# Reordering the software pipeline over node groups between the first and second edge passes: the transpose and multiply orders, the three engine loops that follow them, and how Gelu is signalled

A Trainium2 kernel in raw Bass, reviewed for correctness before it was run.

## The reference

~~~python
import numpy as np
import jax
import jax.numpy as jnp
def _softmax(x, axis=-1):
    return jax.nn.softmax(x, axis=axis)
def _gelu(x):
    return jax.nn.gelu(x, approximate=True)
def _silu(x):
    return jax.nn.silu(x)
def _sigmoid(x):
    return jax.nn.sigmoid(x)
def _layernorm(x, axis=-1, eps=1e-05):
    m = jnp.mean(x, axis=axis, keepdims=True)
    v = jnp.var(x, axis=axis, keepdims=True)
    return (x - m) / jnp.sqrt(v + eps)
def _scatter_add(tgt, idx, src, axis=0):
    return tgt.at[idx].add(src)
def _segment_sum(src, seg, n):
    return jax.ops.segment_sum(src, seg, n)
kernel_name = 'mk_gnn_preln_d4_gnn_r8_3bf275'
def setup_inputs(seed: int=0):
    np.random.seed(seed)
    _w = jnp.asarray
    def _rec_inputs():
        import jax
        import jax.numpy as jnp
        _gk = jax.random.key(seed)
        x = -0.0005121 + 1.001 * jax.random.normal(jax.random.fold_in(_gk, 1), (6250, 64), jnp.float32)
        src = jax.random.randint(jax.random.fold_in(_gk, 2), (200000,), 0, 6250, jnp.int32)
        dst = jax.random.randint(jax.random.fold_in(_gk, 3), (200000,), 0, 6250, jnp.int32)
        _o = jnp.argsort(dst, stable=True)
        src = src[_o]
        dst = dst[_o]
        edge_type_8 = jax.random.randint(jax.random.fold_in(_gk, 13), (200000,), 0, 8, jnp.int32)
        edge_weight = jax.random.uniform(jax.random.fold_in(_gk, 14), (200000,), jnp.float32, 0.0, 1)
        return (x, src, dst, edge_type_8, edge_weight)
    x, src, dst, edge_type_8, edge_weight = _rec_inputs()
    def _L0_gnn_setup():
        import jax, jax.numpy as jnp
        import numpy as np
        N_NODES = 6250
        key = jax.random.key(seed)
        k = jax.random.split(key, 7)
        N, E, D = (N_NODES, 100000, 64)
        x = jax.random.normal(k[0], (N, D), dtype=jnp.float32)
        edge_src = jax.random.randint(k[1], (E,), 0, N, dtype=jnp.int32)
        edge_dst = jax.random.randint(k[2], (E,), 0, N, dtype=jnp.int32)
        s1 = 1.0 / np.sqrt(D)
        w1 = jax.random.uniform(k[3], (D, D), jnp.float32, -s1, s1)
        b1 = jax.random.uniform(k[4], (D,), jnp.float32, -s1, s1)
        w2 = jax.random.uniform(k[5], (D, D), jnp.float32, -s1, s1)
        b2 = jax.random.uniform(k[6], (D,), jnp.float32, -s1, s1)
        return {'x': x, 'edge_src': edge_src, 'edge_dst': edge_dst, 'w1': w1, 'b1': b1, 'w2': w2, 'b2': b2}
    _L0_gnn_all = _L0_gnn_setup()
    _L0_gnn_in = {k: v for k, v in _L0_gnn_all.items() if k in ('w1', 'b1', 'w2', 'b2')}
    del _L0_gnn_all
    def _L1_gnn_setup():
        import jax, jax.numpy as jnp
        import numpy as np
        N_NODES = 12500
        N_EDGES = 200000
        IN_CH = 64
        OUT_CH = 64
        key = jax.random.key(seed)
        k1, k2, k3, k4 = jax.random.split(key, 4)
        x = jax.random.normal(k1, (N_NODES, IN_CH), dtype=jnp.float32)
        edge_index = jax.random.randint(k2, (2, N_EDGES), 0, N_NODES, dtype=jnp.int64)
        W1 = jax.random.normal(k3, (2 * IN_CH, OUT_CH), dtype=jnp.float32) * (1.0 / np.sqrt(2 * IN_CH))
        b1 = jnp.zeros((OUT_CH,), dtype=jnp.float32)
        W2 = jax.random.normal(k4, (OUT_CH, OUT_CH), dtype=jnp.float32) * (1.0 / np.sqrt(OUT_CH))
        b2 = jnp.zeros((OUT_CH,), dtype=jnp.float32)
        return {'x': x, 'edge_index': edge_index, 'W1': W1, 'b1': b1, 'W2': W2, 'b2': b2}
    _L1_gnn_all = _L1_gnn_setup()
    _L1_gnn_in = {k: v for k, v in _L1_gnn_all.items() if k in ('W1', 'b1', 'W2', 'b2')}
    del _L1_gnn_all
    def _L2_gnn_setup():
        import jax, jax.numpy as jnp
        import numpy as np
        N_NODES = 6250
        N_EDGES = 100000
        D_IN = 64
        D_OUT = 64
        key = jax.random.key(seed)
        ks = jax.random.split(key, 8)
        feat = jax.random.normal(ks[0], (N_NODES, D_IN), dtype=jnp.float32)
        weight = jax.random.uniform(ks[1], (N_EDGES,), dtype=jnp.float32)
        W_self = jax.random.normal(ks[2], (D_OUT, D_IN), dtype=jnp.float32) * 0.1
        b_self = jax.random.normal(ks[3], (D_OUT,), dtype=jnp.float32) * 0.1
        W_neigh = jax.random.normal(ks[4], (D_OUT, D_IN), dtype=jnp.float32) * 0.1
        b_neigh = jax.random.normal(ks[5], (D_OUT,), dtype=jnp.float32) * 0.1
        src = jax.random.randint(ks[6], (N_EDGES,), 0, N_NODES, dtype=jnp.int64)
        dst = jax.random.randint(ks[7], (N_EDGES,), 0, N_NODES, dtype=jnp.int64)
        return {'feat': feat, 'weight': weight, 'W_self': W_self, 'b_self': b_self, 'W_neigh': W_neigh, 'b_neigh': b_neigh, 'src': src, 'dst': dst}
    _L2_gnn_all = _L2_gnn_setup()
    _L2_gnn_in = {k: v for k, v in _L2_gnn_all.items() if k in ('W_self', 'b_self', 'W_neigh', 'b_neigh')}
    del _L2_gnn_all
    def _L3_gnn_setup():
        import jax, jax.numpy as jnp
        import numpy as np
        N_NODES = 6250
        N_EDGES = 100000
        D_IN, D_HID, D_OUT = (64, 64, 64)
        N_REL, N_BASES = (8, 4)
        def _per_edge_inv_deg(dst, edge_type, n_nodes, n_rel):
            deg = jnp.zeros((n_rel, n_nodes), jnp.float32).at[edge_type, dst].add(1.0)
            return 1.0 / jnp.maximum(deg[edge_type, dst], 1.0)
        def _rgcn_conv(x, src, dst, edge_type, inv_deg, basis, comp, root, bias):
            n_nodes = x.shape[0]
            xs = x[src]
            c = comp[edge_type]
            m = c[:, 0:1] * (xs @ basis[0])
            for b in range(1, basis.shape[0]):
                m = m + c[:, b:b + 1] * (xs @ basis[b])
            agg = jax.ops.segment_sum(m * inv_deg[:, None], dst, num_segments=n_nodes)
            return agg + x @ root + bias
        key = jax.random.key(seed)
        ks = jax.random.split(key, 12)
        x = jax.random.normal(ks[0], (N_NODES, D_IN), dtype=jnp.float32)
        src = jax.random.randint(ks[1], (N_EDGES,), 0, N_NODES)
        dst = jax.random.randint(ks[2], (N_EDGES,), 0, N_NODES)
        edge_index = jnp.stack([src, dst]).astype(jnp.int64)
        edge_type = jax.random.randint(ks[3], (N_EDGES,), 0, N_REL).astype(jnp.int64)
        s = 0.1
        return {'x': x, 'edge_index': edge_index, 'edge_type': edge_type, 'basis1': jax.random.normal(ks[4], (N_BASES, D_IN, D_HID), jnp.float32) * s, 'comp1': jax.random.normal(ks[5], (N_REL, N_BASES), jnp.float32) * s, 'root1': jax.random.normal(ks[6], (D_IN, D_HID), jnp.float32) * s, 'bias1': jnp.zeros((D_HID,), jnp.float32), 'basis2': jax.random.normal(ks[7], (N_BASES, D_HID, D_OUT), jnp.float32) * s, 'comp2': jax.random.normal(ks[8], (N_REL, N_BASES), jnp.float32) * s, 'root2': jax.random.normal(ks[9], (D_HID, D_OUT), jnp.float32) * s, 'bias2': jnp.zeros((D_OUT,), jnp.float32)}
    _L3_gnn_all = _L3_gnn_setup()
    _L3_gnn_in = {k: v for k, v in _L3_gnn_all.items() if k in ('basis1', 'comp1', 'root1', 'bias1', 'basis2', 'comp2', 'root2', 'bias2')}
    del _L3_gnn_all
    return {'x': x, 'src': src, 'dst': dst, 'edge_type_8': edge_type_8, 'edge_weight': edge_weight, 'L0_gnn_w1': _L0_gnn_in['w1'], 'L0_gnn_b1': _L0_gnn_in['b1'], 'L0_gnn_w2': _L0_gnn_in['w2'], 'L0_gnn_b2': _L0_gnn_in['b2'], 'L1_gnn_W1': _L1_gnn_in['W1'], 'L1_gnn_b1': _L1_gnn_in['b1'], 'L1_gnn_W2': _L1_gnn_in['W2'], 'L1_gnn_b2': _L1_gnn_in['b2'], 'L2_gnn_W_self': _L2_gnn_in['W_self'], 'L2_gnn_b_self': _L2_gnn_in['b_self'], 'L2_gnn_W_neigh': _L2_gnn_in['W_neigh'], 'L2_gnn_b_neigh': _L2_gnn_in['b_neigh'], 'L3_gnn_basis1': _L3_gnn_in['basis1'], 'L3_gnn_comp1': _L3_gnn_in['comp1'], 'L3_gnn_root1': _L3_gnn_in['root1'], 'L3_gnn_bias1': _L3_gnn_in['bias1'], 'L3_gnn_basis2': _L3_gnn_in['basis2'], 'L3_gnn_comp2': _L3_gnn_in['comp2'], 'L3_gnn_root2': _L3_gnn_in['root2'], 'L3_gnn_bias2': _L3_gnn_in['bias2']}
def reference(x, src, dst, edge_type_8, edge_weight, L0_gnn_w1, L0_gnn_b1, L0_gnn_w2, L0_gnn_b2, L1_gnn_W1, L1_gnn_b1, L1_gnn_W2, L1_gnn_b2, L2_gnn_W_self, L2_gnn_b_self, L2_gnn_W_neigh, L2_gnn_b_neigh, L3_gnn_basis1, L3_gnn_comp1, L3_gnn_root1, L3_gnn_bias1, L3_gnn_basis2, L3_gnn_comp2, L3_gnn_root2, L3_gnn_bias2):
    import jax
    import jax.numpy as jnp
    def _L0_gnn_ref(x, edge_src, edge_dst, w1, b1, w2, b2):
        import jax, jax.numpy as jnp
        import numpy as np
        N_NODES = 6250
        N = N_NODES
        ones = jnp.ones(edge_src.shape[0], dtype=jnp.float32)
        out_deg = jax.ops.segment_sum(ones, edge_src, num_segments=N)
        in_deg = jax.ops.segment_sum(ones, edge_dst, num_segments=N)
        prod = out_deg[edge_src] * in_deg[edge_dst]
        prod = jnp.where(prod == 0, 1.0, prod)
        norm = jax.lax.rsqrt(prod)
        msg = x[edge_src] * norm[:, None]
        agg = jax.ops.segment_sum(msg, edge_dst, num_segments=N)
        h = jnp.einsum('nd,dh->nh', agg, w1) + b1
        h = jax.nn.gelu(h, approximate=False)
        out = jnp.einsum('nh,hd->nd', h, w2) + b2
        return out
    def _L1_gnn_ref(x, edge_index, W1, b1, W2, b2):
        import jax, jax.numpy as jnp
        import numpy as np
        N_NODES = 12500
        N_EDGES = 200000
        IN_CH = 64
        OUT_CH = 64
        src = edge_index[0]
        dst = edge_index[1]
        xi = x[dst]
        xj = x[src]
        h = jnp.concatenate([xi, xj - xi], axis=-1)
        h = jax.nn.relu(h @ W1 + b1)
        h = jax.nn.relu(h @ W2 + b2)
        out = jax.ops.segment_max(h, dst, num_segments=x.shape[0])
        return jnp.where(jnp.isfinite(out), out, jnp.zeros_like(out))
    def _L2_gnn_ref(feat, weight, W_self, b_self, W_neigh, b_neigh, src, dst):
        import jax, jax.numpy as jnp
        import numpy as np
        N_NODES = 6250
        N_EDGES = 100000
        D_IN = 64
        D_OUT = 64
        n = feat.shape[0]
        msg = feat[src] * weight[:, None]
        neigh_sum = jax.ops.segment_sum(msg, dst, num_segments=n)
        deg = jax.ops.segment_sum(jnp.ones_like(weight), dst, num_segments=n)
        h_neigh = neigh_sum / jnp.maximum(deg, 1.0)[:, None]
        rst = feat @ W_self.T + b_self + (h_neigh @ W_neigh.T + b_neigh)
        return rst
    def _L3_gnn_ref(x, edge_index, edge_type, basis1, comp1, root1, bias1, basis2, comp2, root2, bias2):
        import jax, jax.numpy as jnp
        import numpy as np
        N_NODES = 6250
        N_EDGES = 100000
        D_IN, D_HID, D_OUT = (64, 64, 64)
        N_REL, N_BASES = (8, 4)
        def _per_edge_inv_deg(dst, edge_type, n_nodes, n_rel):
            deg = jnp.zeros((n_rel, n_nodes), jnp.float32).at[edge_type, dst].add(1.0)
            return 1.0 / jnp.maximum(deg[edge_type, dst], 1.0)
        def _rgcn_conv(x, src, dst, edge_type, inv_deg, basis, comp, root, bias):
            n_nodes = x.shape[0]
            xs = x[src]
            c = comp[edge_type]
            m = c[:, 0:1] * (xs @ basis[0])
            for b in range(1, basis.shape[0]):
                m = m + c[:, b:b + 1] * (xs @ basis[b])
            agg = jax.ops.segment_sum(m * inv_deg[:, None], dst, num_segments=n_nodes)
            return agg + x @ root + bias
        src, dst = (edge_index[0], edge_index[1])
        inv_deg = _per_edge_inv_deg(dst, edge_type, x.shape[0], comp1.shape[0])
        h = _rgcn_conv(x, src, dst, edge_type, inv_deg, basis1, comp1, root1, bias1)
        h = jax.nn.relu(h)
        return _rgcn_conv(h, src, dst, edge_type, inv_deg, basis2, comp2, root2, bias2)
    edge_index = jnp.stack([src, dst])
    h = jnp.maximum(_layernorm(x, axis=-1), 0.0)
    x = x + _L0_gnn_ref(h, src, dst, L0_gnn_w1, L0_gnn_b1, L0_gnn_w2, L0_gnn_b2)
    h = jnp.maximum(_layernorm(x, axis=-1), 0.0)
    x = x + _L1_gnn_ref(h, edge_index, L1_gnn_W1, L1_gnn_b1, L1_gnn_W2, L1_gnn_b2)
    h = jnp.maximum(_layernorm(x, axis=-1), 0.0)
    x = x + _L2_gnn_ref(h, edge_weight, L2_gnn_W_self, L2_gnn_b_self, L2_gnn_W_neigh, L2_gnn_b_neigh, src, dst)
    h = jnp.maximum(_layernorm(x, axis=-1), 0.0)
    x = x + _L3_gnn_ref(h, edge_index, edge_type_8, L3_gnn_basis1, L3_gnn_comp1, L3_gnn_root1, L3_gnn_bias1, L3_gnn_basis2, L3_gnn_comp2, L3_gnn_root2, L3_gnn_bias2)
    return x
_drawn_inputs = setup_inputs
def setup_inputs(seed=0):
    import zlib
    import numpy as np
    out = dict(_drawn_inputs(seed))
    spreads = {'L1_gnn_b1': (0.0, 0.1),
     'L1_gnn_b2': (0.0, 0.1),
     'L3_gnn_bias1': (0.0, 0.1),
     'L3_gnn_bias2': (0.0, 0.1)}
    factors = {'L0_gnn_b1': 2.982}
    for name, (base, spread) in spreads.items():
        noise = np.random.default_rng([zlib.crc32(name.encode()), seed]).standard_normal(out[name].shape)
        drawn = base * np.exp(spread * noise) if base else spread * noise
        out[name] = jnp.asarray(drawn.astype(out[name].dtype))
    for name, factor in factors.items():
        out[name] = (out[name] * factor).astype(out[name].dtype)
    return out
~~~

## The kernel before

This version passed the check below.

Parts that the change does not touch are left out, as marked.

~~~python
import concourse.bass as bass
from concourse import mybir
from contextlib import ExitStack
N = 6250
E = 200000
D = 64
T = 8
NB = 4
P = 128
J = 50
NPAD = P * J
ST = 2
GH = 2
G = ST * GH
SH = P * GH
SC = ST * SH
K = 4
NI = -(-E // (SC * K))
NS = NI * K
EP = NS * SC
EH = EP // ST
NCH = NS * G
AW = D + T
JG = 10
NG = J // JG
HB = 16
NHB = NCH // HB
PEEL = 2
EPS = 1e-5
ROUND = 1.5 * 2.0 ** 23
def gnn_kernel(nc, x, src, dst, typ, wgt, dst_row, prev_row, typ_row,
# ... lines 32 to 36 left out
    ALU = mybir.AluOpType
    ACT = mybir.ActivationFunctionType
    AX = mybir.AxisListType
    tab = nc.dram_tensor("node_table", [NPAD, D], f32).ap()
    ytab = nc.dram_tensor("typed_table", [NPAD * T, D], f32).ap()
    spread = nc.dram_tensor("spread_table", [EP + NPAD, AW], f32).ap()
    scans = nc.dram_tensor("scan_rows", [EP, D], f32).ap()
    flags_d = nc.dram_tensor("keep_and_type_rows", [2, EP], bf16).ap()
    with ExitStack() as ctx:
        def sb(name, shape, dt=f32):
            return ctx.enter_context(nc.sbuf_tensor(name, shape, dt))
        def sem(name):
            return ctx.enter_context(nc.semaphore(name))
# ... lines 50 to 85 left out
        ones = sb("ones", [P, J])
        bd = {n: sb(f"bd_{n}", [P, P]) for n in ("g1", "g2", "ea", "eb", "sf", "ng", "r1", "r2", "w2")}
        bias = {n: sb(f"bias_{n}", [P, D]) for n in ("g1", "g2", "ea", "sf", "ng", "r1", "r2")}
        eb2 = sb("eb2", [P, 1])
        wz = [sb(f"wz{n}", [P, 2, T * D]) for n in range(2)]
# ... lines 91 to 122 left out
        ps = ctx.enter_context(nc.psum_tensor("ps", [P, 8 * 512], f32))
# ... lines 124 to 153 left out
        s_scan = sem("superchunks_scanned")
        s_back = sem("scans_transposed_back")
        s_evac = sem("scan_rows_evacuated")
        s_dump = [sem(f"scan_rows_dumped{k}") for k in range(K)]
        s_keep = [sem(f"keep_loaded{h}") for h in range(K // 2)]
        s_axe = [sem(f"spread_rows_loaded{h}") for h in range(K // 2)]
        s_axc = sem("spread_rows_split")
        s_cross = sem("crossing_rows_masked")
        s_crs = sem("crossing_rows_summed")
        s_mid = sem("middle_row_loaded")
        s_fil = sem("target_rows_filled")
        s_hsum = sem("edge_hidden_summed")
        s_tpr = sem("type_products_made")
        s_relu = sem("edge_hidden_rectified")
        s_mlp = sem("edge_mlp_multiplied")
        s_zed = sem("edge_mlp_rectified")
        s_wsum = sem("inverse_counts_summed")
        s_wev = sem("inverse_counts_kept")
        s_lin = sem("node_features_ready")
        s_lt = sem("node_groups_transposed")
        s_lc = sem("node_transposes_copied")
        s_lm = sem("node_groups_multiplied")
        s_le = sem("node_products_read")
        s_ym = sem("typed_columns_multiplied")
        s_ya = sem("typed_columns_read")
        s_yd = [sem(f"typed_rows_written{k}") for k in range(2)]
        s_sq = sem("sqrt_input_ready")
        s_rt = sem("sqrt_done")
        s_iota = sem("first_iotas_made")
        s_cen = sem("gpsimd_chain")
        s_gi = sem("gelu_input_ready")
        s_go = sem("gelu_done")
        s_go_pool = sem("gathers_begun")
        s_go_pe = sem("products_begun")
        s_go_sp = sem("flag_loads_begun")
        s_fin = sem("result_ready")
        s_out = sem("result_written")
        MLP = 1
        PADDED = [s for s in range(NS - K, NS) if EH + s * SH >= E]
        NPASS = 5
        idx_tab = [src_i, src_i, src_i, srct_i, srct_i]
        wgt_tab = [None, None, wgt_s, inv_s, inv_s]
        IDXF = NS + K
        ORDER_T, ORDER_M = [], []
        for t in range(NG + 2):
            for name, g in (("g2", t - 1), ("ab", t - 2), ("g1", t)):
                if 0 <= g < NG:
                    ORDER_T.append((name, g))
                    ORDER_M += [("ea", g), ("eb", g)] if name == "ab" else [(name, g)]
        ORDER_T += [("sf", g) for g in range(NG)]
        ORDER_M += [("sf", g) for g in range(NG)]
        for t in range(NG + 1):
            if t > 0:
                ORDER_T.append(("y0", t - 1))
            if t < NG:
                ORDER_T.append(("ng", t))
                ORDER_M.append(("ng", t))
            if t > 0:
                ORDER_M.append(("y0", t - 1))
        for name in ("r1", "y1", "r2"):
            ORDER_T += [(name, g) for g in range(NG)]
            ORDER_M += [(name, g) for g in range(NG)]
        BY_VECTOR = [key for key in ORDER_T if key[0] != "g2"]
        PLAIN = [key for key in ORDER_M if key[0] not in ("y0", "y1")]
        def product_slot(key):
            return 3 if key[0] in ("ng", "r1", "r2") else 2 + PLAIN.index(key) % 2
        def slot_read(key):
            before = [n for n, other in enumerate(PLAIN[:PLAIN.index(key)]) if product_slot(other) == product_slot(key)]
            return before[-1] + 1 if before else 0
        def features_used(c):
            if c < 2:
                return 0
            name, g = ORDER_T[c - 2]
            return ORDER_M.index(("eb" if name == "ab" else name, g)) + 1
        def plain_until(name):
            return max(n for n, key in enumerate(PLAIN) if key[0] == name) + 1
        def since(eng, semaphore, value):
            if not isinstance(value, int) or value > 0:
                eng.wait_ge(semaphore, value)
        def steps(eng, count, per, body, lag=0, tail=0):
            for i in range(PEEL):
                for k in range(per):
                    body(per * i + k, i, k, lambda n, s=per * i + k: s >= n)
            with eng.Fori(PEEL, count - tail) as i:
                for k in range(per):
                    body(i * per + k, i, k, lambda n: True)
            for i in range(count - tail, count):
                for k in range(per):
                    body(per * i + k, i, k, lambda n: True)
            for k in range(lag):
                body(per * count + k, count, k, lambda n, k=k: n > k)
        def is_at(s, unit):
            return isinstance(s, int) and s == unit
# ... lines 247 to 253 left out
        zero_parts = -(-zero_rows // zero_per)
        n_w = 2 * len(bd) + len(bias) + 2 + 6 + 1
        block = ctx.enter_context(nc.Block())
        @block.sync
        def _(sp):
# ... lines 259 to 268 left out
            sp.wait_ge(s_zs, 1)
            for n, (w, b) in {"g1": (gcn_w1, gcn_b1), "g2": (gcn_w2, gcn_b2),
                              "ea": (edge_w1[0:D, :], edge_b1), "eb": (edge_w1[D:2 * D, :], None),
                              "sf": (self_wT, self_b), "ng": (neigh_wT, neigh_b),
# ... lines 273 to 275 left out
                if b is not None:
                    sp.dma_start(bias[n][:, :], b[None, :].to_broadcast([P, D])).then_inc(s_w, 16)
            for h in range(ST):
                sp.dma_start(eb2[D * h:D * h + D, :], edge_b2[:, None]).then_inc(s_w, 16)
# ... lines 280 to 284 left out
            sp.wait_ge(s_rowd, 32)
            def table(q, rows, parts):
                for g in range(parts):
                    c = slice(g * J // parts, (g + 1) * J // parts)
                    sp.wait_ge(s_tabrdy, 1 + (q - 1) * NG + g + 1 if q else 1)
                    sp.dma_start(tab.rearrange("(p j) d -> p j d", j=J)[:, c, :], rows[:, c, :]).then_inc(s_tab, 16)
            def typed_table(m):
                rows = ytab.rearrange("(p j t) d -> p j (t d)", j=J, t=T)
                for y in range(J // 5):
                    c = 5 * y + 5
                    sp.wait_ge(s_ya, m * J + c)
                    sp.dma_start(rows[:, 5 * y:c, :], ysl[:, y % 2, :, :]).then_inc(s_yd[y % 2], 16)
            def load_flags(q, s, h):
                n_rows = 2 if q == MLP else 1
# ... lines 299 to 302 left out
            def load_spread(s, h):
                for n in range(ST):
                    rows = spread[bass.ds(n * EH + s * SH, 2 * SH), :]
                    sp.dma_start(axe[:, 2 * h:2 * h + 2, n, :, :].rearrange("p k g d -> p k (g d)"),
                                 rows.rearrange("(k p g) d -> p k (g d)", k=2, g=GH)).then_inc(s_axe[h], 16)
            def edge_pass(q):
                if q == MLP:
# ... lines 310 to 344 left out
            for g in range(NG):
                c = slice(g * JG, g * JG + JG)
                sp.wait_ge(s_fin, g + 1)
                sp.dma_start(out.rearrange("(p j) d -> p j d", j=J)[:, c, :], ws[0:N // J, c, :]).then_inc(s_out, 16)
            for h in range(K // 2):
                sp.wait_ge(s_keep[h], 32 * NI * NPASS)
            sp.wait_ge(s_out, 16 * NG)
        @block.gpsimd
        def _(pool):
# ... lines 354 to 377 left out
            def follow(ins):
                passed[0] += 1
                ins.then_inc(s_cen, 1)
                pool.wait_ge(s_cen, passed[0])
            def sums(rows, result):
                w = D // 2
                while w:
# ... lines 385 to 390 left out
            follow(nc.gpsimd.tensor_tensor(hs[:, :, :], xs[:, :, :], st[2][:, :].unsqueeze(2).to_broadcast([P, J, D]),
                                           ALU.subtract))
            follow(nc.gpsimd.tensor_tensor(ws[:, :, :], hs[:, :, :], hs[:, :, :], ALU.mult))
            sums(ws, st[0][:, :])
            nc.gpsimd.tensor_scalar(st[0][:, :], st[0][:, :], 1.0 / D, EPS, ALU.mult, ALU.add).then_inc(s_sq, 1)
            def edge_pass(q):
# ... lines 397 to 402 left out
                def step(s, i, k, live):
                    pool.wait_ge(s_idx, q * IDXF + s + 1)
                    since(pool, s_turn, q * NS + s - (K - 1))
                    pool.sem_inc(s_go_pool, 1)
                    for g in range(G):
                        if any(is_at(s, unit) for unit in PADDED) and g % ST == ST - 1:
# ... lines 409 to 417 left out
                for j in range(J):
                    nc.gpsimd.indirect_dma_start(es[:, j, :], None, scans[:, :],
                                                 bass.IndirectOffsetOnAxis(ap=end_i[:, j:j + 1], axis=0)
                                                 ).then_inc(s_ends[j // JG], 16)
# ... lines 422 to 431 left out
        def _(act):
            act.wait_ge(s_zs, 1)
            act.wait_ge(s_edge, 16)
            act.wait_ge(s_x, 16)
            for z in range(zero_parts):
                r = min(zero_per, zero_rows - z * zero_per)
                act.dma_start(spread[z * zero_per:z * zero_per + r, :].rearrange("(p r) d -> p (r d)", p=P),
                              zero[:, 0:r // P * AW]).then_inc(s_zero, 16)
            roots = [0]
            def root(c=slice(0, J)):
                roots[0] += 1
                act.wait_ge(s_sq, roots[0])
                nc.scalar.activation(st[1][:, c], st[0][:, c], ACT.Sqrt).then_inc(s_rt, 1)
            def keep_transposed(name, g):
                c = ORDER_T.index((name, g))
                act.wait_ge(s_lt, c + 1)
                since(act, s_lm, features_used(c))
                nc.scalar.copy(tsl[:, c % 2, :], wide(c % 2)).then_inc(s_lc, 1)
            def typed(m, g, some=range(JG)):
                for j in range(g * JG + some[0], g * JG + some[-1] + 1):
                    act.wait_ge(s_ym, m * J + j + 1)
                    y = j // 5
                    since(act, s_yd[y % 2], 16 * (m * NG + y // 2))
                    nc.scalar.copy(ysl[:, y % 2, j % 5, :], bank(4 + j % 2)).then_inc(s_ya, 1)
            def group(g):
                return slice(g * JG, g * JG + JG)
            def edge_pass(q):
                lag = 3 if q == MLP else 1
                def step(s, i, k, live):
                    b = k % 2
                    if q == MLP and live(0):
                        act.wait_ge(s_axe[k // 2], 32 * (i + 1))
                        since(act, s_turn, q * NS + s - 1)
                        for to, first in ((axf, 0), (axl, T)):
                            last = nc.scalar.copy(to[:, b, :, :, :].rearrange("p g t d -> p t g d"),
                                                  axe[:, k, :, :, first:first + D])
                        last.then_inc(s_axc, 1)
                    if q == MLP and live(1):
                        act.wait_ge(s_hsum, s)
                        nc.scalar.activation(hsm[:, 1 - b, :], hsm[:, 1 - b, :], ACT.Relu).then_inc(s_relu, 1)
                    if q == MLP and live(2):
                        act.wait_ge(s_mlp, s - 1)
                        since(act, s_scan, q * NS + s - 3)
                        nc.scalar.activation(zed[:, b, :], bank(6, SH), ACT.Relu,
                                             bias=eb2[:, 0:1]).then_inc(s_zed, 1)
                        act.wait_ge(s_wsum, s - 1)
                        nc.scalar.copy(inv_s[:, bass.ds((s - 2) * G, G)], bank(7, G)).then_inc(s_wev, 1)
                    if live(lag):
                        i1, k1 = lagged(i, k, lag)
                        act.wait_ge(s_back, q * NS + s - lag + 1)
                        since(act, s_dump[k1], 16 * (q * NI + i1))
                        nc.scalar.copy(dmp[:, k1, :, :, :],
                                       bank(2 + k1 % 2, G * D).rearrange("p (g t d) -> p t g d", g=GH, t=ST)
                                       ).then_inc(s_evac, 1)
                steps(act, NI, K, step, lag)
            root()
            root()
            act.wait_ge(s_w, 16 * n_w)
            edge_pass(0)
            root()
            for t in range(NG + 2):
                if 0 <= t - 1 < NG:
                    keep_transposed("g2", t - 1)
                if 0 <= t - 2 < NG:
                    keep_transposed("ab", t - 2)
                if 0 <= t - 1 < NG:
                    root(group(t - 1))
                if t < NG:
                    keep_transposed("g1", t)
                    act.wait_ge(s_gi, t + 1)
                    nc.scalar.activation(hs[:, group(t), :], hs[:, group(t), :], ACT.Gelu).then_inc(s_go, 1)
            edge_pass(1)
            for g in range(NG):
                root(group(g))
            for g in range(NG):
                keep_transposed("sf", g)
            edge_pass(2)
            for t in range(NG + 1):
                if t > 0:
                    keep_transposed("y0", t - 1)
                if t < NG:
                    keep_transposed("ng", t)
                if t > 0:
                    typed(0, t - 1, range(JG // 2))
                if t < NG:
                    root(group(t))
                if t > 0:
                    typed(0, t - 1, range(JG // 2, JG))
            for g in range(NG):
                keep_transposed("r1", g)
            edge_pass(3)
            for g in range(NG):
                keep_transposed("y1", g)
                typed(1, g)
            for g in range(NG):
                keep_transposed("r2", g)
            edge_pass(4)
            act.wait_ge(s_zero, 16 * zero_parts)
        @block.vector
        def _(dve):
            v = nc.vector
# ... lines 533 to 539 left out
            def rsqrt(result, c=slice(0, J)):
                roots[0] += 1
                dve.wait_ge(s_rt, roots[0])
                link(v.reciprocal(result, st[1][:, c]))
            def cols(a, w=J):
                return a.unsqueeze(2).to_broadcast([P, w, D])
            def rows(a, n=J):
                return a[:, :].unsqueeze(1).to_broadcast([P, n, D])
            def group(g):
                return slice(g * JG, g * JG + JG)
            def centre(c):
                link(v.tensor_reduce(out=st[0][:, c], in_=xs[:, c, :], axis=AX.X, op=ALU.add))
                link(v.tensor_scalar(st[2][:, c], st[0][:, c], 1.0 / D, None, ALU.mult))
                link(v.tensor_tensor(hs[:, c, :], xs[:, c, :], cols(st[2][:, c], JG), ALU.subtract))
                link(v.tensor_tensor(ws[:, c, :], hs[:, c, :], hs[:, c, :], ALU.mult))
                link(v.tensor_reduce(out=st[0][:, c], in_=ws[:, c, :], axis=AX.X, op=ALU.add))
                root_input(v.tensor_scalar(st[0][:, c], st[0][:, c], 1.0 / D, EPS, ALU.mult, ALU.add))
            def norm(c):
                rsqrt(st[2][:, c], c)
                return v.scalar_tensor_tensor(out=hs[:, c, :], in0=hs[:, c, :], scalar=0.0,
                                              in1=cols(st[2][:, c], JG), op0=ALU.max, op1=ALU.mult)
            def product(name, g, write):
                key = (name, g)
                dve.wait_ge(s_lm, ORDER_M.index(key) + 1)
                write(group(g), wide(product_slot(key)).rearrange("p (j d) -> p j d", d=D)).then_inc(s_le, 1)
            def products(name, write):
                for g in range(NG):
                    product(name, g, write)
                dve.wait_ge(s_le, plain_until(name))
            def end_rows(q, g):
                c = group(g)
                dve.wait_ge(s_mid, 16 * (q + 1))
                link(v.tensor_tensor(share[:, :, :], rows(mid, JG), cols(cross[:, c], JG), ALU.mult))
                dve.wait_ge(s_ends[g], 16 * JG * (q + 1))
                link(v.tensor_tensor(es[:, c, :], es[:, c, :], share[:, :, :], ALU.max if q == MLP else ALU.add))
            def split(f, q, r):
                link(v.tensor_scalar(q, f, 1.0 / J, -(J - 1) / (2.0 * J), ALU.mult, ALU.add))
# ... lines 577 to 601 left out
            link(v.tensor_tensor(odeg[:, :], odeg[:, :], st[2][:, :], ALU.mult))
            v.scalar_tensor_tensor(out=ws[:, :, :], in0=hs[:, :, :], scalar=0.0, in1=cols(odeg[:, :]),
                                   op0=ALU.max, op1=ALU.mult).then_inc(s_tabrdy, 1)
            def fill_index(q):
# ... lines 606 to 685 left out
                        v.tensor_tensor_scan(scn[:, 1 - b, :], keep[:, k1, :], values,
                                             scn[:, b, SH - 1:SH], ALU.mult, op).then_inc(s_scan, 1)
                steps(dve, NI, K, step, 1, tail=1)
            edge_pass(0)
            dve.wait_ge(s_cc, NS)
            link(v.tensor_copy(cnt[:, :, :].rearrange("p j t -> p (j t)"), bank(4, J * T)))
            link(v.tensor_reduce(out=deg[:, :], in_=cnt[:, :, :], axis=AX.X, op=ALU.add))
            v.tensor_tensor_scan(csum[:, :], ones[:, :], deg[:, :], 0.0, ALU.mult, ALU.add).then_inc(s_tot, 1)
            link(v.tensor_scalar(dmask[:, :], deg[:, :], 1.0, None, ALU.min))
            dve.wait_ge(s_pre, 1)
            link(v.tensor_copy(pre[:, :], bank(6, 1)))
            link(v.tensor_scalar(csum[:, :], csum[:, :], pre[:, 0:1], None, ALU.add))
            v.tensor_scalar(end_i[:, :], csum[:, :], -1.0, 0.0, ALU.add, ALU.max).then_inc(s_endi, 1)
            link(v.tensor_tensor(st[2][:, :], csum[:, :], deg[:, :], ALU.subtract))
            link(v.tensor_tensor(st[2][:, :], st[2][:, :], nid[:, :], ALU.subtract))
            link(v.tensor_tensor(st[2][:, :], st[2][:, :], dmask[:, :], ALU.mult))
            link(v.tensor_tensor(start_i[:, :], st[2][:, :], nid[:, :], ALU.add))
            link(v.tensor_tensor(cross[:, :], csum[:, :], deg[:, :], ALU.subtract))
            link(v.tensor_scalar(cross[:, :], cross[:, :], float(EH), None, ALU.is_lt))
            link(v.scalar_tensor_tensor(out=cross[:, :], in0=csum[:, :], scalar=float(EH), in1=cross[:, :],
                                        op0=ALU.is_gt, op1=ALU.mult))
            root_input(v.tensor_scalar(st[0][:, :], deg[:, :], 1.0, None, ALU.max))
            rsqrt(gcnf[:, :])
            link(v.tensor_tensor(gcnf[:, :], gcnf[:, :], dmask[:, :], ALU.mult))
            link(v.reciprocal(meanf[:, :], st[0][:, :]))
            link(v.tensor_tensor(meanf[:, :], meanf[:, :], dmask[:, :], ALU.mult))
            link(v.tensor_scalar(cnt[:, :, :], cnt[:, :, :], 1.0, None, ALU.max))
            link(v.reciprocal(ax[:, :, D:AW], cnt[:, :, :]))
            link(v.tensor_tensor(xs[:, :, :], xs[:, :, :], rows(bias["g2"]), ALU.add))
            for t in range(NG + 2):
                if 0 <= t - 2 < NG:
                    norm(group(t - 2)).then_inc(s_lin, 1)
                if 0 <= t - 1 < NG:
                    c = group(t - 1)
                    product("g2", t - 1, lambda c, o: v.tensor_tensor(xs[:, c, :], o, xs[:, c, :], ALU.add))
                    dve.wait_ge(s_le, PLAIN.index(("g2", t - 1)) + 1)
                    centre(c)
                if 0 <= t - 2 < NG:
                    product("ea", t - 2, lambda c, o: v.tensor_tensor(ax[:, c, 0:D], o, rows(bias["ea"], JG), ALU.add))
                    product("eb", t - 2, lambda c, o: v.tensor_copy(ws[:, c, :], o))
                    dve.wait_ge(s_le, PLAIN.index(("eb", t - 2)) + 1)
                    dve.sem_inc(s_sprd, 1)
                    dve.sem_inc(s_tabrdy, 1)
                if t < NG:
                    c = group(t)
                    end_rows(0, t)
                    v.tensor_tensor(ws[:, c, :], es[:, c, :], cols(gcnf[:, c], JG), ALU.mult).then_inc(s_lin, 1)
                    product("g1", t, lambda c, o: v.tensor_tensor(hs[:, c, :], o, rows(bias["g1"], JG), ALU.add))
                    dve.wait_ge(s_le, PLAIN.index(("g1", t)) + 1)
                    dve.sem_inc(s_gi, 1)
            link(v.tensor_tensor(es[:, :, :], ax[:, :, 0:D], cols(cross[:, :]), ALU.mult))
            link(v.tensor_tensor(cnt[:, :, :], ax[:, :, D:AW], cross[:, :].unsqueeze(2).to_broadcast([P, J, T]), ALU.mult))
            link(v.tensor_reduce(out=crow[0][:, D:P], in_=es[:, :, :].rearrange("p j d -> p d j"), axis=AX.X, op=ALU.add))
            v.tensor_copy(crow[1][:, D:P - T], crow[0][:, D + T:P])
            v.tensor_reduce(out=crow[1][:, P - T:P], in_=cnt[:, :, :].rearrange("p j t -> p t j"), axis=AX.X,
                            op=ALU.add).then_inc(s_cross, 1)
            fill_index(1)
            edge_pass(1)
            for t in range(NG + 1):
                if t > 0:
                    norm(group(t - 1)).then_inc(s_tabrdy, 1)
                if t < NG:
                    c = group(t)
                    end_rows(1, t)
                    link(v.tensor_tensor(es[:, c, :], es[:, c, :], cols(dmask[:, c], JG), ALU.mult))
                    link(v.tensor_tensor(xs[:, c, :], xs[:, c, :], es[:, c, :], ALU.add))
                    centre(c)
            fill_index(2)
            dve.wait_ge(s_tabrdy, 1 + 2 * NG)
            dve.sem_inc(s_lin, NG)
            products("sf", lambda c, o: v.tensor_tensor(rs[:, c, :], o, rows(bias["sf"], JG), ALU.add))
            link(v.tensor_tensor(xs[:, :, :], xs[:, :, :], rs[:, :, :], ALU.add))
            link(v.tensor_tensor(xs[:, :, :], xs[:, :, :], rows(bias["ng"]), ALU.add))
            edge_pass(2)
            for t in range(NG + 1):
                if t > 0:
                    norm(group(t - 1)).then_inc(s_lin, 1)
                if t < NG:
                    c = group(t)
                    end_rows(2, t)
                    v.tensor_tensor(ws[:, c, :], es[:, c, :], cols(meanf[:, c], JG), ALU.mult).then_inc(s_lin, 1)
                    product("ng", t, lambda c, o: v.tensor_tensor(xs[:, c, :], o, xs[:, c, :], ALU.add))
                    dve.wait_ge(s_le, PLAIN.index(("ng", t)) + 1)
                    centre(c)
            fill_index(3)
            dve.wait_ge(s_lin, BY_VECTOR.index(("r1", 0)))
            dve.sem_inc(s_lin, NG)
            products("r1", lambda c, o: v.tensor_tensor(rs[:, c, :], o, rows(bias["r1"], JG), ALU.add))
            edge_pass(3)
            for t in range(NG):
                c = group(t)
                end_rows(3, t)
                link(v.tensor_tensor(es[:, c, :], es[:, c, :], cols(dmask[:, c], JG), ALU.mult))
                link(v.tensor_tensor(es[:, c, :], es[:, c, :], rs[:, c, :], ALU.add))
                v.tensor_scalar(hs[:, c, :], es[:, c, :], 0.0, None, ALU.max).then_inc(s_lin, 1)
            fill_index(4)
            dve.wait_ge(s_lin, BY_VECTOR.index(("r2", 0)))
            dve.sem_inc(s_lin, NG)
            products("r2", lambda c, o: v.tensor_tensor(rs[:, c, :], o, rows(bias["r2"], JG), ALU.add))
            link(v.tensor_tensor(xs[:, :, :], xs[:, :, :], rs[:, :, :], ALU.add))
            edge_pass(4)
            for t in range(NG):
                c = group(t)
                end_rows(4, t)
                link(v.tensor_tensor(es[:, c, :], es[:, c, :], cols(dmask[:, c], JG), ALU.mult))
                v.tensor_tensor(ws[:, c, :], es[:, c, :], xs[:, c, :], ALU.add).then_inc(s_fin, 1)
        @block.tensor
        def _(pe):
# ... lines 794 to 802 left out
            steps(pe, NHB // 2, 2, count_sources, tail=1)
            def turn(name, g, rows):
                key = (name, g)
                c = ORDER_T.index(key)
                if name == "g2":
                    pe.wait_ge(s_go, g + 1)
                else:
                    pe.wait_ge(s_lin, BY_VECTOR.index(key) + 1)
                since(pe, s_lc, c - 1)
                for q in range(JG // 2):
                    last = nc.tensor.transpose(wide(c % 2)[:, q * P:q * P + P],
                                               rows[:, g * JG + 2 * q:g * JG + 2 * q + 2, :].rearrange("p j d -> p (j d)"),
                                               ident[:, :])
                last.then_inc(s_lt, 1)
            def multiply(name, g, features=None):
                key = (name, g)
                c = ORDER_T.index((features or name, g))
                pe.wait_ge(s_lc, c + 1)
                since(pe, s_le, slot_read(key))
                for q in range(JG // 2):
                    last = nc.tensor.matmul(wide(product_slot(key))[:, q * P:q * P + P],
                                            tsl[:, c % 2, q * P:q * P + P], bd[name][:, :], start=True, stop=True)
                last.then_inc(s_lm, 1)
            def products(name, rows):
                turn(name, 0, rows)
                for g in range(NG):
                    if g + 1 < NG:
                        turn(name, g + 1, rows)
                    multiply(name, g)
            def typed(m, g):
                c = ORDER_T.index((f"y{m}", g))
                pe.wait_ge(s_lc, c + 1)
                for j in range(g * JG, g * JG + JG):
# ... lines 836 to 840 left out
                pe.wait_ge(s_ym, m * J + g * JG + JG)
                pe.sem_inc(s_lm, 1)
            def edge_pass(q):
                mlp = q == MLP
# ... lines 845 to 848 left out
                def step(s, i, k, live):
                    b = k % 2
                    if live(0):
# ... lines 852 to 857 left out
                        else:
                            since(pe, s_scan, q * NS + s - 1)
                        pe.sem_inc(s_go_pe, 1)
                        for g in range(GH):
                            last = nc.tensor.transpose(by_edge(bank(b, SH), g),
                                                       gat[:, k, g, :, :].rearrange("p t d -> p (t d)"), ident[:, :])
                        if mlp:
                            pe.wait_ge(s_axc, s + 1)
                            since(pe, s_tpr, s - 1)
                            pe.sem_inc(s_go_pe, 1)
                            for to, rows in ((bank(4 + b, SH), axf), (bank(4 + b)[:, SH:2 * SH], axl)):
                                for g in range(GH):
                                    last = nc.tensor.transpose(by_edge(to, g), rows[:, b, g, :, :].rearrange("p t d -> p (t d)"),
                                                               ident[:, :])
                        last.then_inc(s_turn, 1)
# ... lines 873 to 875 left out
                            last = nc.tensor.matmul(bank(4, J * T), oh[:, b, :, g], olt[:, b, :, g],
                                                    start=is_at(s, 0) and g == 0,
                                                    stop=is_at(s, NS - 1) and g == G - 1)
                        last.then_inc(s_cc, 1)
                    if mlp and live(1):
                        pe.wait_ge(s_relu, s)
                        since(pe, s_zed, s - 1)
                        pe.sem_inc(s_go_pe, 1)
                        nc.tensor.matmul(bank(6, SH), bd["w2"][:, :], hsm[:, 1 - b, :],
                                         start=True, stop=True).then_inc(s_mlp, 1)
                        pe.wait_ge(s_tpr, s)
                        since(pe, s_wev, s - 1)
                        for g in range(GH):
                            last = nc.tensor.matmul(bank(7)[:, ST * g:ST * g + ST], by_edge(tpr[:, 1 - b, :], g),
                                                    pair[:, :], start=True, stop=True)
                        last.then_inc(s_wsum, 1)
                    if live(lag):
                        b1 = (k - lag) % 2
                        pe.wait_ge(s_scan, q * NS + s - lag + 1)
                        since(pe, s_evac, q * NS + s - lag - 1)
                        pe.sem_inc(s_go_pe, 1)
                        for g in range(GH):
                            last = nc.tensor.transpose(bank(2 + b1)[:, g * P:g * P + P],
                                                       by_edge(scn[:, b1, :], g), ident[:, :])
                        last.then_inc(s_back, 1)
                steps(pe, NI, K, step, lag, tail=1)
            edge_pass(0)
            pe.wait_ge(s_tot, 1)
            nc.tensor.matmul(bank(6, 1), lower[:, :], csum[:, J - 1:J], start=True, stop=True).then_inc(s_pre, 1)
            for t in range(NG + 2):
                if 0 <= t - 1 < NG:
                    turn("g2", t - 1, hs)
                if 0 <= t - 2 < NG:
                    turn("ab", t - 2, hs)
                if 0 <= t - 1 < NG:
                    multiply("g2", t - 1)
                if 0 <= t - 2 < NG:
                    multiply("ea", t - 2, "ab")
                    multiply("eb", t - 2, "ab")
                if t < NG:
                    turn("g1", t, ws)
                    multiply("g1", t)
            pe.wait_ge(s_le, plain_until("eb"))
            pe.wait_ge(s_cross, 1)
            for n in range(2):
                last = nc.tensor.matmul(ps[:, 512 * 6 + n:512 * 6 + n + 1], crow[n][:, :], ones[:, 0:1],
                                        start=True, stop=True)
            last.then_inc(s_crs, 1)
            edge_pass(1)
            products("sf", hs)
            pe.wait_ge(s_le, plain_until("sf"))
            edge_pass(2)
            for t in range(NG + 1):
                if t > 0:
                    turn("y0", t - 1, hs)
                if t < NG:
                    turn("ng", t, ws)
                    multiply("ng", t)
                if t > 0:
                    typed(0, t - 1)
            products("r1", hs)
            pe.wait_ge(s_le, plain_until("r1"))
            pe.wait_ge(s_ya, J)
            edge_pass(3)
            for g in range(NG):
                turn("y1", g, hs)
                typed(1, g)
            products("r2", hs)
            pe.wait_ge(s_le, plain_until("r2"))
            pe.wait_ge(s_ya, 2 * J)
            edge_pass(4)
def kernel(**inputs):
# ... lines 948 to 974 left out
    for name, value in data:
        arrays[f"in_{name}"] = _np.ascontiguousarray(value)
        args.append(nc.dram_tensor(f"in_{name}", value.shape, _mybir.dt.from_np(value.dtype), kind="ExternalInput").ap())
    out = nc.dram_tensor("out_0", (N, D), _mybir.dt.float32, kind="ExternalOutput").ap()
# ... lines 979 to 982 left out
~~~

## The change

Between edge pass 0 and edge pass 1, each node group goes through the first GCN product, Gelu, the second product with layer norm, and the two edge-MLP products, with groups overlapped across trips. The change puts `g1` of group t at the head of each trip in `ORDER_T`, `ORDER_M` and the loops of the tensor, scalar and vector engines. Gelu of one group can then run while the tensor and vector engines handle the older groups. The scalar engine waits directly on `s_le` for the Gelu input, so `s_gi` and a vector-engine wait are removed.

~~~diff
--- before.py
+++ after.py
@@ -180,9 +180,8 @@
         s_sq = sem("sqrt_input_ready")
         s_rt = sem("sqrt_done")
         s_iota = sem("first_iotas_made")
         s_cen = sem("gpsimd_chain")
-        s_gi = sem("gelu_input_ready")
         s_go = sem("gelu_done")
         s_go_pool = sem("gathers_begun")
         s_go_pe = sem("products_begun")
         s_go_sp = sem("flag_loads_begun")
@@ -195,9 +194,9 @@
         wgt_tab = [None, None, wgt_s, inv_s, inv_s]
         IDXF = NS + K
         ORDER_T, ORDER_M = [], []
         for t in range(NG + 2):
-            for name, g in (("g2", t - 1), ("ab", t - 2), ("g1", t)):
+            for name, g in (("g1", t), ("g2", t - 1), ("ab", t - 2)):
                 if 0 <= g < NG:
                     ORDER_T.append((name, g))
                     ORDER_M += [("ea", g), ("eb", g)] if name == "ab" else [(name, g)]
         ORDER_T += [("sf", g) for g in range(NG)]
@@ -489,18 +488,19 @@
             act.wait_ge(s_w, 16 * n_w)
             edge_pass(0)
             root()
             for t in range(NG + 2):
+                if t < NG:
+                    keep_transposed("g1", t)
                 if 0 <= t - 1 < NG:
                     keep_transposed("g2", t - 1)
                 if 0 <= t - 2 < NG:
                     keep_transposed("ab", t - 2)
+                if t < NG:
+                    act.wait_ge(s_le, PLAIN.index(("g1", t)) + 1)
+                    nc.scalar.activation(hs[:, group(t), :], hs[:, group(t), :], ACT.Gelu).then_inc(s_go, 1)
                 if 0 <= t - 1 < NG:
                     root(group(t - 1))
-                if t < NG:
-                    keep_transposed("g1", t)
-                    act.wait_ge(s_gi, t + 1)
-                    nc.scalar.activation(hs[:, group(t), :], hs[:, group(t), :], ACT.Gelu).then_inc(s_go, 1)
             edge_pass(1)
             for g in range(NG):
                 root(group(g))
             for g in range(NG):
@@ -712,10 +712,16 @@
             link(v.tensor_scalar(cnt[:, :, :], cnt[:, :, :], 1.0, None, ALU.max))
             link(v.reciprocal(ax[:, :, D:AW], cnt[:, :, :]))
             link(v.tensor_tensor(xs[:, :, :], xs[:, :, :], rows(bias["g2"]), ALU.add))
             for t in range(NG + 2):
+                if t < NG:
+                    c = group(t)
+                    end_rows(0, t)
+                    v.tensor_tensor(ws[:, c, :], es[:, c, :], cols(gcnf[:, c], JG), ALU.mult).then_inc(s_lin, 1)
                 if 0 <= t - 2 < NG:
                     norm(group(t - 2)).then_inc(s_lin, 1)
+                if t < NG:
+                    product("g1", t, lambda c, o: v.tensor_tensor(hs[:, c, :], o, rows(bias["g1"], JG), ALU.add))
                 if 0 <= t - 1 < NG:
                     c = group(t - 1)
                     product("g2", t - 1, lambda c, o: v.tensor_tensor(xs[:, c, :], o, xs[:, c, :], ALU.add))
                     dve.wait_ge(s_le, PLAIN.index(("g2", t - 1)) + 1)
@@ -725,15 +731,8 @@
                     product("eb", t - 2, lambda c, o: v.tensor_copy(ws[:, c, :], o))
                     dve.wait_ge(s_le, PLAIN.index(("eb", t - 2)) + 1)
                     dve.sem_inc(s_sprd, 1)
                     dve.sem_inc(s_tabrdy, 1)
-                if t < NG:
-                    c = group(t)
-                    end_rows(0, t)
-                    v.tensor_tensor(ws[:, c, :], es[:, c, :], cols(gcnf[:, c], JG), ALU.mult).then_inc(s_lin, 1)
-                    product("g1", t, lambda c, o: v.tensor_tensor(hs[:, c, :], o, rows(bias["g1"], JG), ALU.add))
-                    dve.wait_ge(s_le, PLAIN.index(("g1", t)) + 1)
-                    dve.sem_inc(s_gi, 1)
             link(v.tensor_tensor(es[:, :, :], ax[:, :, 0:D], cols(cross[:, :]), ALU.mult))
             link(v.tensor_tensor(cnt[:, :, :], ax[:, :, D:AW], cross[:, :].unsqueeze(2).to_broadcast([P, J, T]), ALU.mult))
             link(v.tensor_reduce(out=crow[0][:, D:P], in_=es[:, :, :].rearrange("p j d -> p d j"), axis=AX.X, op=ALU.add))
             v.tensor_copy(crow[1][:, D:P - T], crow[0][:, D + T:P])
@@ -902,20 +901,21 @@
             edge_pass(0)
             pe.wait_ge(s_tot, 1)
             nc.tensor.matmul(bank(6, 1), lower[:, :], csum[:, J - 1:J], start=True, stop=True).then_inc(s_pre, 1)
             for t in range(NG + 2):
+                if t < NG:
+                    turn("g1", t, ws)
                 if 0 <= t - 1 < NG:
                     turn("g2", t - 1, hs)
+                if t < NG:
+                    multiply("g1", t)
                 if 0 <= t - 2 < NG:
                     turn("ab", t - 2, hs)
                 if 0 <= t - 1 < NG:
                     multiply("g2", t - 1)
                 if 0 <= t - 2 < NG:
                     multiply("ea", t - 2, "ab")
                     multiply("eb", t - 2, "ab")
-                if t < NG:
-                    turn("g1", t, ws)
-                    multiply("g1", t)
             pe.wait_ge(s_le, plain_until("eb"))
             pe.wait_ge(s_cross, 1)
             for n in range(2):
                 last = nc.tensor.matmul(ps[:, 512 * 6 + n:512 * 6 + n + 1], crow[n][:, :], ones[:, 0:1],
~~~

## The check

The check is the build for the chip, then a run in the instruction-level simulator with its race detector on. The run must end, and the outputs must be finite and agree with the reference within bounds. The ways it can end:

A. it passes
B. a data race: two accesses to the same memory (SBUF, PSUM or DRAM) that nothing orders, a PSUM bank conflict among them
C. a semaphore race: a wait that different increments can meet, or an increment or clear that is not ordered with a wait and can change what the wait sees
D. deadlock or hang: instructions wait on each other for ever, whether the build finds the cycle, the simulator stops, or the run times out
E. NaN or inf turns up in an output or on the way
F. wrong values: finite, but they differ from the reference by more than the check allows
G. a read of memory that was never written or still holds another tile's data, or an access out of bounds
H. the build refuses the kernel: no space, an operand or instruction that the hardware rules do not allow, or a check of the builder such as low-precision accumulation
I. the chip stops the program with an error

## The review, before the run

With NG = 5, `ORDER_T` becomes g1_0 | g1_1 g2_0 | g1_2 g2_1 ab_0 | g1_3 g2_2 ab_1 | g1_4 g2_3 ab_2 | g2_4 ab_3 | ab_4. Its length stays 15, and the matching `ORDER_M` prefix stays 20. Every index from `sf` onward, `plain_until("eb")` = 20 and later slot parities are unchanged.

**Order agreement.**
- The tensor engine turns g1, g2, ab and multiplies g1, g2, ea, eb, matching both lists.
- The scalar engine keeps g1, g2, ab.
- The vector engine reads g1, g2, ea, eb, so `s_le` counts in `PLAIN` order.
- `s_lin` is raised by the `ws` write for g1_t and then by `norm(group(t - 2))`. `BY_VECTOR` is g1_0, g1_1, g1_2, ab_0, g1_3, ab_1, g1_4, ab_2, ab_3, ab_4. They match.

**Deadlock.** The tightest trip is t = 2.
- `turn("g1",2)` needs `s_lin` 3, and `turn("g2",1)` needs `s_go` 2 from trip 1.
- `multiply("g1",2)` needs `s_lc` 4 and `s_le` 2. The copy behind it needs only `s_lm` 2.
- `turn("ab",0)` needs `s_lin` 4. That comes from `norm`, which needs the root at the end of scalar trip 1 and sits before the vector engine's wait for g1_2.
- The scalar copy of ab_0 needs `s_lm` 4, which is g1_2, multiplied before that turn. Gelu 2 comes after this copy, and nothing in the trip's turns needs Gelu 2.
- ea_0 needs `s_le` 4 (g1_2 read), and eb_0 needs 5 (g2_1 read). Both reads are reachable.
- Trips 3 and 4 repeat this with `s_le` bounds 6, 7, 8, 9 and 10, 11, 12, 13. Trips 5 and 6 drain with 14 to 18.

No cycle was found.

**Gelu input.** `act.wait_ge(s_le, PLAIN.index(("g1", t)) + 1)` waits for 1, 2, 4, 8, 12. Only the vector engine raises `s_le`, through the completion of each product write in queue order, so these values identify the g1 write. The tensor engine already uses `s_le` this way for slot reuse.

**Removed vector wait.** The next vector access to `hs` of group t is `centre` in trip t+1. It follows `product("g2", t)`, which is ordered through Gelu, `s_go`, the transpose and `s_lm`. `norm` writes `hs` of group t-2 while `product("g1", t)` writes group t, so the columns are disjoint.

**`ws`.** Group t is read by the g1 transpose. `centre` overwrites it a trip later, after the g1_t product has been awaited. The eb product then writes it after linked operations. The table DMA waits on `s_tabrdy`, raised after the eb wait.

**PSUM transpose slots.** `since(pe, s_lc, c - 1)` protects `wide(c % 2)`. The place deserving least trust is c = 1. It is now g1_1 rather than g2_0, so `wide(1)`, which appears to cover banks 2 and 3, is no longer guarded by Gelu following the scalar evacuations of edge pass 0. It waits for `s_lin` 2, which follows `dve.wait_ge(s_ends[g], ...)`. Those gathers read `scans`, whose rows were dumped after `s_evac`, so the evacuations come first provided the elided gather code awaits all dumps. The unchanged y1_0 (c = 35, also `wide(1)`) relies on the same chain after edge pass 3, and that version passed.

**PSUM product slots.** g1_1 is now the first user of slot 3. The `pre` copy from bank 6 and the `cnt` copy from bank 4 are linked before the first `s_lin`. Each product matmul starts and stops by itself, so no accumulation crosses groups.

**`tsl`.** `features_used` gives 0, 0, 1, 2, 3, 4, 5, 7, 8, 9, 11, 12, 13, 15, 16. Each value is the last product of the entry two places earlier.

**Roots.** `centre(t-1)`, `root(group(t-1))` and `norm` in the next trip keep their relative order, so `s_sq` and `s_rt` counts are unchanged.

**Build and numerics.** `PLAIN` and `group` are in scope, and both visible uses of `s_gi` are gone. Shapes, dtypes and arithmetic are unchanged.

Chances: A 92%, B 3%, C 1%, D 2%, E 0.3%, F 0.7%, G 0.3%, H 0.5%, I 0.2%.

Forecast: A

## The result

The version passed the check.

## Which parts matter

Each of these was run through the same check:

- the change without its part at lines 184 to 184 (from `s_gi = sem("gelu_input_ready")`) of the kernel before: passed the check

## Why

The change moves `g1` in five places that must agree: the two order lists and the three engine loops. The run passed. The counts below are read from the code, and the altered variants named are not run.

**List against loops.** With NG = 5, `ORDER_T` starts g1_0, g1_1, g2_0, g1_2, g2_1, ab_0, and `ORDER_M` starts g1_0, g1_1, g2_0, g1_2, g2_1, ea_0, eb_0. The tensor engine turns and multiplies in these orders, the scalar engine copies in the first, and the vector engine reads in the second. Every wait computed with `.index(...)` therefore names the event it means. Had the list kept g1 last while the loops moved, the same waits would have counted other events.

**`s_lin`.** In trip t = 2 the vector engine raises it first for the `ws` write of g1_2 (value 3), then for `norm(group(0))` (value 4). `BY_VECTOR` has g1_2 at index 2 and ab_0 at index 3, so the waits are 3 and 4. With `norm` ahead of the `ws` write, the g1_2 transpose could start on the increment meant for ab_0.

**`norm` against `g1`.** On the vector engine `norm(group(t - 2))` comes before `product("g1", t, ...)`. On the tensor engine `multiply("g1", t)` comes before `turn("ab", t - 2, hs)`. If both pairs were swapped, the vector engine would wait on `s_lm` for g1_t ahead of its `norm`. The tensor engine, ahead of its g1 multiply, would wait on `s_lin` for that `norm`. That would be a cycle.

**`root` at the end of the scalar trip.** It waits on `s_sq`, raised by `centre(t-1)`, which follows the g2 product. That product needs the scalar copy of g2, which precedes `root` in the trip. A `root` before that copy would block the scalar engine on work that needs the copy.

**Gelu without `s_gi`.** `act.wait_ge(s_le, PLAIN.index(("g1", t)) + 1)` waits for 1, 2, 4, 8 and 12. In the visible code only the vector product writes raise `s_le`, in `PLAIN` order. A wait of t + 1 here would let Gelu 2 start at 3, before g1_2 is written.

**The removed vector wait.** From trip 1 to trip 4, `dve.wait_ge(s_le, PLAIN.index(("g2", t - 1)) + 1)` follows in the same trip. Its value is one above g1_t's count, so it also covers the g1 write.

**`wide(1)` after edge pass 0.** Slot 1 is now first used by g1_1 instead of g2_0, which waited for Gelu. Before `turn("g1", 1, ws)` the tensor engine has run `multiply("g1", 0)`, with `pe.wait_ge(s_lc, c + 1)` at 1. That count comes from the scalar copy of g1_0, queued behind all scalar evacuations of edge pass 0. The old guard relied on the same scalar queue order.

**`tsl` and `ws`.** `features_used(c)` gives 0, 0, 1, 2, 3, 4, 5, 7 and so on; from the third value on, each is the count of products up to the last one of the entry two places earlier. `centre` overwrites `ws` of group t - 1 only after the vector engine has waited for that group's g1 product.

**What is not settled.** The run that kept the `s_gi` declaration also passed. It shows only that an unused semaphore is harmless, since every moved block was still moved. No run separates the reordering from the new Gelu wait. The definitions of `wide` and `link` and the code before the end-row gathers are not visible, so bank numbers are inferred.

## On a chip

The pass says nothing about how much time the new overlap saves. Each of trips 1 to 4 still has both a Gelu and a Sqrt, and the Trainium skill's page "ScalarE: Activation LUTs" puts their anchors in different table sets, with about 2.66 µs for each switch. That page also says the functions are piecewise cubics with error budgets. Agreement on a chip is a separate measurement.

## The review in hindsight

The forecast of A was right. It was decided by writing out `ORDER_T` and `BY_VECTOR` and checking the orders against the three loops, the `s_lin` sequence and the five Gelu waits. The trip t = 2 walk for deadlock also used the right counts.

One step was weaker than the code allowed. For `wide(1)` the review made safety depend on "provided the elided gather code awaits all dumps". A visible chain closes it: `multiply("g1", 0)` runs on the tensor engine before `turn("g1", 1, ws)` and waits for `s_lc` 1. The scalar engine raises that count only after its edge-pass evacuations.

For the removed vector wait, the review went through Gelu, `s_go` and `s_lm`. The g2 wait on `s_le` in the same trip, from trip 1 to trip 4, is shorter and covers the g1 write directly.

## What to carry to other kernels

When a software pipeline is reordered, write out the shared order lists with real numbers and check every engine's loop against them, including the order of increments on any semaphore raised at two places. Look for pairs of engines where each waits ahead of the work the other needs. When a private semaphore is replaced by a position in a shared count, confirm that one engine raises the count in exactly that order. For a buffer slot that gains a new first user, look for the guard in earlier waits of the same engine as well as in that user's own waits.
